# A change to a kernel

A Trainium2 kernel in Tile for eight cores. Each change is traced through the code before it is run; then its result is given, and at the end why.

## The inputs

From the reference program:

~~~python
kernel_name = 'mk_sandwich_d1_jaxref_r4_343e3b'
_drawn_inputs = setup_float32
def setup_float32(seed: int=0):
    np.random.seed(seed)
    _w = jnp.asarray
    def _L0_attn_setup():
        import jax, jax.numpy as jnp
        import numpy as np
        H = 16
        G = 4
        THETA = 10000.0
        def _rope(x, cos, sin):
            x0 = x[..., ::2]
            x1 = x[..., 1::2]
            r0 = x0 * cos - x1 * sin
            r1 = x0 * sin + x1 * cos
            return jnp.stack([r0, r1], axis=-1).reshape(x.shape)
        key = jax.random.key(0)
        ks = jax.random.split(key, 5)
        B, S, D = (2, 512, 256)
        return {'x': jax.random.normal(ks[0], (B, S, D), jnp.float32), 'Wq': jax.random.normal(ks[1], (D, D), jnp.float32) * 0.02, 'Wk': jax.random.normal(ks[2], (D, D // G), jnp.float32) * 0.02, 'Wv': jax.random.normal(ks[3], (D, D // G), jnp.float32) * 0.02, 'Wo': jax.random.normal(ks[4], (D, D), jnp.float32) * 0.02}
    _L0_attn_in = _L0_attn_setup()
    def _L0_ffn_setup():
        import jax, jax.numpy as jnp
        import numpy as np
        THRESH_FACTOR = 0.7
        def ternary_quantize(w):
            delta = THRESH_FACTOR * jnp.mean(jnp.abs(w))
            return jnp.where(w > delta, 1.0, jnp.where(w < -delta, -1.0, 0.0)).astype(w.dtype)
        key = jax.random.key(0)
        k1, k2, k3 = jax.random.split(key, 3)
        B, S, D_IN, D_OUT = (8, 1024, 256, 256)
        inp = {'input': jax.random.normal(k1, (B, S, D_IN), dtype=jnp.float32), 'weight': jax.random.normal(k2, (D_OUT, D_IN), dtype=jnp.float32) * (1.0 / np.sqrt(D_IN)), 'alpha': jnp.ones((1,), dtype=jnp.float32), 'bias': jax.random.normal(k3, (D_OUT,), dtype=jnp.float32) * (1.0 / np.sqrt(D_IN))}
        return inp
    _L0_ffn_in = _L0_ffn_setup()
    _d = {'L0_attn_x': _L0_attn_in['x'], 'L0_attn_Wq': _L0_attn_in['Wq'], 'L0_attn_Wk': _L0_attn_in['Wk'], 'L0_attn_Wv': _L0_attn_in['Wv'], 'L0_attn_Wo': _L0_attn_in['Wo'], 'L0_ffn_weight': _L0_ffn_in['weight'], 'L0_ffn_alpha': _L0_ffn_in['alpha'], 'L0_ffn_bias': _L0_ffn_in['bias']}
    _x0 = _d['L0_attn_x']
    _d['L0_attn_x'] = jax.random.normal(jax.random.fold_in(jax.random.key(0), 1), (8, 1024, 256), dtype=_x0.dtype)
    del _x0
    return _d
def setup_float32(seed=0):
    import zlib
    import numpy as np
    out = dict(_drawn_inputs(seed))
    spreads = {}
    factors = {'L0_attn_Wq': 3.738, 'L0_attn_Wk': 3.697, 'L0_ffn_bias': 8.0}
    for name, (base, spread) in spreads.items():
        noise = np.random.default_rng([zlib.crc32(name.encode()), seed]).standard_normal(out[name].shape)
        drawn = base * np.exp(spread * noise) if base else spread * noise
        out[name] = jnp.asarray(drawn.astype(out[name].dtype))
    for name, factor in factors.items():
        out[name] = (out[name] * factor).astype(out[name].dtype)
    return out
def setup_inputs():
    return {k: jnp.asarray(v).astype(jnp.bfloat16) for k, v in setup_float32(0).items()}
~~~

## The kernel

This version passes the check below.

~~~python
import numpy as np
import ml_dtypes
from concourse import mybir
B, S, D = 8, 1024, 256
H, G, HKV, HD = 16, 4, 4, 16
NT = 8
CHUNKS = [(0, 2), (2, 6), (6, 7), (7, 8)]
LAG = 2
AF = mybir.ActivationFunctionType
ALU = mybir.AluOpType
AX = mybir.AxisListType
def input_shard_spec():
    return {"L0_attn_x": (("core_a", "core_b", "hbm"), None, None)}
def _tables():
    inv = (1.0 / np.power(np.float32(10000.0), np.arange(0, D, 2, dtype=np.float32) / np.float32(D))).astype(np.float32)
    tok = np.arange(S).reshape(128, NT).T.reshape(-1)
    ang = (tok.astype(np.float32)[:, None] * inv[None, :]).astype(np.float32).astype(np.float64)
    cos, sin = np.cos(ang), np.sin(ang)
    sign = np.where(np.arange(HD) % 2 == 0, -1.0, 1.0)
    q = np.zeros((128, HKV, S))
    for g in range(HKV):
        for hh in range(G):
            f = (g * G + hh) * (HD // 2) + np.arange(HD) // 2
            q[hh * 32:hh * 32 + 16, g] = cos[:, f].T
            q[hh * 32 + 16:hh * 32 + 32, g] = (sin[:, f] * sign[None, :]).T
    k = np.zeros((128, S))
    f = np.arange(HD) // 2
    for g in range(HKV):
        k[g * 16:g * 16 + 16] = cos[:, f].T
        k[64 + g * 16:64 + g * 16 + 16] = (sin[:, f] * sign[None, :]).T
    rep = np.zeros((128, HKV, 128))
    for g in range(HKV):
        for c in range(128):
            rep[g * 16 + c % 16, g, c] = 1.0
            rep[64 + g * 16 + c % 16, g, c] = 1.0
    bf = ml_dtypes.bfloat16
    return q.astype(bf), k.astype(bf), rep.astype(bf), np.eye(128).astype(bf)
def kernel(tc, ins, outs):
    nc = tc.nc
    bf, f32 = mybir.dt.bfloat16, mybir.dt.float32
    qtab_np, ktab_np, rep_np, id_np = _tables()
    qtab_d = nc.inline_tensor(qtab_np, name="qtab")
    ktab_d = nc.inline_tensor(ktab_np, name="ktab")
    rep_d = nc.inline_tensor(rep_np, name="rep")
    id_d = nc.inline_tensor(id_np, name="ident")
    x_d = ins["L0_attn_x"]
    out_d = outs[0]
    groups = [list(range(8))]
    ET = mybir.EngineType
    PE, DVE, ACT, POOL = ET.PE, ET.DVE, ET.Activation, ET.Pool
    import contextlib
    with contextlib.ExitStack() as es:
        cst = es.enter_context(tc.sbuf_pool(name="cst", bufs=1))
        wk = es.enter_context(tc.sbuf_pool(name="wk", bufs=4))
        pp = es.enter_context(tc.sbuf_pool(name="pp", bufs=7))
        sp = es.enter_context(tc.psum_pool(name="sp", bufs=2))
        avp = es.enter_context(tc.psum_pool(name="avp", bufs=1))
        mp = es.enter_context(tc.psum_pool(name="mp", bufs=1))
        x_sb = cst.tile([128, NT, D], bf, name="x_sb")
        xv = x_d[0].rearrange("(p t) d -> p t d", p=128)
        ident = cst.tile([128, 128], bf, name="ident")
        wk_raw = cst.tile([128, 2, 64], bf, name="wk_raw")
        wq_raw = cst.tile([128, 2, D], bf, name="wq_raw")
        ktab = cst.tile([128, S], bf, name="ktab_sb")
        rep = cst.tile([128, HKV, 128], bf, name="rep_sb")
        qtab = cst.tile([128, HKV, S], bf, name="qtab_sb")
        wv = cst.tile([128, 2, 64], bf, name="wv")
        wo = cst.tile([128, 2, D], bf, name="wo")
        fw = cst.tile([128, 2, D], bf, name="fw")
        bias = cst.tile([128, D], bf, name="bias")
        alpha = cst.tile([128, 1], bf, name="alpha")
        warm = cst.tile([128, 1], f32, name="warm")
        eps = cst.tile([128, 1], f32, name="eps")
        nc.vector.memset(eps[:], 1e-5)
        def wview(k):
            return ins[k][:, :].rearrange("(j p) n -> p j n", p=128)
        c0 = CHUNKS[0][1] * 128
        nc.scalar.dma_start(out=wk_raw[:], in_=wview("L0_attn_Wk"))
        nc.scalar.dma_start(out=wq_raw[:], in_=wview("L0_attn_Wq"))
        nc.scalar.activation(warm[:], eps[:], AF.Sqrt)
        nc.gpsimd.dma_start(out=ident[:], in_=id_d[:])
        nc.sync.dma_start(out=x_sb[:, 0:2], in_=xv[:, 0:2])
        nc.sync.dma_start(out=x_sb[:, 2:4], in_=xv[:, 2:4])
        nc.sync.dma_start(out=ktab[:], in_=ktab_d[:])
        nc.sync.dma_start(out=rep[:], in_=rep_d[:])
        nc.sync.dma_start(out=qtab[:, 0, 0:c0], in_=qtab_d[:, 0, 0:c0])
        nc.sync.dma_start(out=x_sb[:, 4:6], in_=xv[:, 4:6])
        nc.sync.dma_start(out=x_sb[:, 6:8], in_=xv[:, 6:8])
        nc.sync.dma_start(out=wv[:], in_=wview("L0_attn_Wv"))
        nc.sync.dma_start(out=qtab[:, 1:, 0:c0], in_=qtab_d[:, 1:, 0:c0])
        nc.sync.dma_start(out=qtab[:, :, c0:], in_=qtab_d[:, :, c0:])
        nc.sync.dma_start(out=wo[:], in_=wview("L0_attn_Wo"))
        nc.sync.dma_start(out=fw[:], in_=wview("L0_ffn_weight"))
        nc.sync.dma_start(out=bias[:], in_=ins["L0_ffn_bias"][None, :].to_broadcast([128, D]))
        nc.sync.dma_start(out=alpha[:], in_=ins["L0_ffn_alpha"][None, :].to_broadcast([128, 1]))
        nhalf = cst.tile([128, 8], f32, name="nhalf")
        nc.vector.memset(nhalf[:], -0.5)
        vext = cst.tile([128, NT, HKV, 17], bf, name="vext")
        nc.vector.memset(vext[:, :, :, 16:17], 1.0)
        onesm = cst.tile([128, 128], f32, name="onesm")
        nc.vector.memset(onesm[:], 0.7 / (D * D))
        wkk = cst.tile([128, 2, 2, 64], bf, name="wkk")
        wqq = [cst.tile([128, 2, G, 2, HD], bf, name=f"wqq{g}") for g in range(HKV)]
        def stack_k():
            nc.gpsimd.tensor_copy(wkk[:, :, 0], wk_raw[:])
            for e in range(2):
                nc.gpsimd.tensor_copy(wkk[:, :, 1].rearrange("p j (c e) -> p j c e", e=2)[:, :, :, e],
                                      wk_raw[:].rearrange("p j (c e) -> p j c e", e=2)[:, :, :, 1 - e])
        def stack_q(g):
            for j in range(2):
                wq_v = wq_raw[:, j, g * 64:(g + 1) * 64].rearrange("p (h c) -> p h c", c=HD)
                nc.gpsimd.tensor_copy(wqq[g][:, j, :, 0], wq_v)
                for e in range(2):
                    nc.gpsimd.tensor_copy(wqq[g][:, j, :, 1].rearrange("p h (c e) -> p h c e", e=2)[:, :, :, e],
                                          wq_v.rearrange("p h (c e) -> p h c e", e=2)[:, :, :, 1 - e])
        xnT = cst.tile([128, 2, S], bf, name="xnT")
        krep = cst.tile([128, HKV, S], bf, name="krep")
        qrot = cst.tile([128, HKV, S], bf, name="qrot")
        def bank(big, dt, shape):
            n = int(np.prod(shape))
            per = 512 if dt == f32 else 1024
            if big == 2:
                t = avp.tile([128, per], dt, name="av")
            elif big:
                t = sp.tile([128, 3 * per], dt, name="s_ps")
            else:
                t = mp.tile([128, per], dt, name="m_ps")
            v = t[:, 0:n]
            if len(shape) == 2:
                v = v.rearrange("p (a b) -> p a b", a=shape[0])
            if len(shape) == 3:
                v = v.rearrange("p (a b c) -> p a b c", a=shape[0], b=shape[1])
            return v
        sd0 = []
        def rstd_act(mv, n, nm):
            sd = wk.tile([128, n], f32, name=f"sd{nm}")
            nc.scalar.activation(sd[:], mv[:, :, 1], AF.Sqrt, bias=eps[:, 0:1])
            sd0.append(sd)
            r = wk.tile([128, n], f32, name=f"r{nm}")
            nc.vector.reciprocal(r[:], sd[:])
            return r
        def rstd_pool(mv, n, nm):
            ve = wk.tile([128, n], f32, name=f"ve{nm}")
            nc.gpsimd.tensor_scalar(ve[:], mv[:, :, 1], 1e-5, 1.0, ALU.add, ALU.mult)
            r = wk.tile([128, n], f32, name=f"rp{nm}")
            nc.gpsimd.tensor_tensor(r[:], ve[:], nhalf[:, 0:n], ALU.pow)
            return r
        def stats(srcs, nm):
            n = len(srcs)
            st = wk.tile([128, n, 6], f32, name=f"st_{nm}")
            mv = wk.tile([128, n, 2], f32, name=f"mv_{nm}")
            for i, s in enumerate(srcs):
                nc.vector.bn_stats(st[:, i], s)
            for i, s in enumerate(srcs):
                nc.vector.bn_aggr(mv[:, i], st[:, i])
            return mv
        def q_proj(g, t0, t1, big=False):
            n = (t1 - t0) * 128
            cs = slice(t0 * 128, t1 * 128)
            q_ps = bank(big, f32, [n])
            for j in range(2):
                nc.tensor.matmul(q_ps, lhsT=wqq[g][:, j].rearrange("p h a c -> p (h a c)"),
                                 rhs=xnT[:, j, cs], start=j == 0, stop=j == 1)
            nc.vector.tensor_tensor(qrot[:, g, cs], q_ps, qtab[:, g, cs], ALU.mult)
        kp = cst.tile([128, S], bf, name="kp")
        def k_rep(g, t0, t1, act, big):
            cs = slice(t0 * 128, t1 * 128)
            kr_ps = bank(big, f32, [(t1 - t0) * 128])
            nc.tensor.matmul(kr_ps, lhsT=rep[:, g], rhs=kp[:, cs], start=True, stop=True)
            if act:
                nc.scalar.copy(krep[:, g, cs], kr_ps)
            else:
                nc.vector.tensor_copy(krep[:, g, cs], kr_ps)
        def v_proj(t0, n):
            v_ps = bank(2, f32, [n, 64])
            for i in range(n):
                t = t0 + i
                for j in range(2):
                    nc.tensor.matmul(v_ps[:, i], lhsT=xnT[:, j, t * 128:(t + 1) * 128], rhs=wv[:, j], start=j == 0, stop=j == 1)
            nc.vector.tensor_copy(vext[:, t0:t0 + n, :, 0:16], v_ps.rearrange("p t (g c) -> p t g c", g=HKV))
        xc = cst.tile([128, NT, D], f32, name="xc")
        mvs = {}
        fr = {}
        FB = {0: 1, 2: 0, 4: 2, 6: 0}
        def f_stats(t0):
            mv = stats([x_sb[:, t0 + i] for i in range(2)], f"x{t0}")
            for i in range(2):
                mvs[t0 + i] = mv[:, i, 0:1]
            fr[t0] = rstd_act(mv, 2, f"x{t0}") if t0 == 0 else rstd_pool(mv, 2, f"x{t0}")
        def f_norm(t0):
            xT_ps = bank(FB[t0], bf, [2, 256])
            for i in range(2):
                t = t0 + i
                xn = wk.tile([128, D], bf, name="xn")
                nc.vector.tensor_scalar(xn[:], x_sb[:, t], mvs[t], fr[t0][:, i:i + 1], ALU.subtract, ALU.mult)
                for j in range(2):
                    nc.tensor.transpose(xT_ps[:, j, i * 128:(i + 1) * 128], xn[:, j * 128:(j + 1) * 128], ident[:])
            fr[t0] = xT_ps
        def f_copy(t0):
            nc.vector.tensor_copy(xnT[:, :, t0 * 128:(t0 + 2) * 128], fr[t0])
        def f_k(t0):
            cs = slice(t0 * 128, (t0 + 2) * 128)
            k_ps = bank(2 if t0 == 0 else FB[t0], f32, [256])
            for j in range(2):
                nc.tensor.matmul(k_ps, lhsT=wkk[:, j].rearrange("p a c -> p (a c)"), rhs=xnT[:, j, cs], start=j == 0, stop=j == 1)
            nc.vector.tensor_tensor(kp[:, cs], k_ps, ktab[:, cs], ALU.mult)
        woc = cst.tile([128, 2, D], bf, name="woc")
        wT = cst.tile([128, 2, D], bf, name="wT")
        bc = cst.tile([128, D], f32, name="bc")
        def centre(dst, src, nm):
            n = src.shape[1]
            sm = wk.tile([128, n], f32, name=f"sm{nm}")
            nc.vector.tensor_reduce(sm[:], src, axis=AX.X, op=ALU.add)
            nc.vector.tensor_scalar(sm[:], sm[:], 1.0 / D, None, ALU.mult)
            for j in range(n):
                nc.vector.tensor_scalar(dst[:, j], src[:, j], sm[:, j:j + 1], None, ALU.subtract)
        def ternary():
            rs = wk.tile([128, 1], f32, name="rs")
            nc.vector.tensor_reduce(rs[:], fw[:].rearrange("p a b -> p (a b)"), axis=AX.X, op=ALU.add, apply_absolute_value=True)
            d_ps = bank(False, f32, [1])
            nc.tensor.matmul(d_ps, lhsT=onesm[:], rhs=rs[:], start=True, stop=True)
            dl = wk.tile([128, 2], f32, name="dl")
            nc.vector.tensor_copy(dl[:, 0:1], d_ps)
            nc.vector.tensor_scalar(dl[:, 1:2], d_ps, -1.0, None, ALU.mult)
            al = wk.tile([128, 1], f32, name="al")
            nc.vector.tensor_copy(al[:], alpha[:])
            ta = wk.tile([128, 2, D], bf, name="ta")
            tb = wk.tile([128, 2, D], bf, name="tb")
            nc.vector.tensor_scalar(ta[:], fw[:], dl[:, 0:1], al[:, 0:1], ALU.is_gt, ALU.mult)
            nc.vector.tensor_scalar(tb[:], fw[:], dl[:, 1:2], al[:, 0:1], ALU.is_lt, ALU.mult)
            nc.vector.tensor_tensor(ta[:], ta[:], tb[:], ALU.subtract)
            w_ps = bank(False, bf, [2, D])
            for jo in range(2):
                for ji in range(2):
                    nc.tensor.transpose(w_ps[:, ji, jo * 128:(jo + 1) * 128], ta[:, jo, ji * 128:(ji + 1) * 128], ident[:])
            wt = wk.tile([128, 2, D], bf, name="wt")
            nc.vector.tensor_copy(wt[:], w_ps)
            centre(wT, wt[:], "t")
        res = cst.tile([128, NT, D], bf, name="res")
        on = cst.tile([128, NT, D], bf, name="on")
        items = []
        group_of = {}
        for ci, (t0, t1) in enumerate(CHUNKS):
            kpb = 4 // (t1 - t0)
            gps = [(0, 1), (2, 3)] if ci == 0 else [(g,) for g in range(HKV)]
            for gp in gps:
                for k0 in range(0, NT, kpb):
                    for g in gp:
                        for h in range(G):
                            items.append((ci, g, h, list(range(k0, k0 + kpb))))
                for g in gp:
                    group_of[ci, g] = gp
        batches = [items[i:i + 3] for i in range(0, len(items), 3)]
        live = {}
        def scores(b):
            its = batches[b]
            s_ps = sp.tile([128, 3, 512], f32, name="s_ps")
            for k in range(4):
                for i, (ci, g, h, ks) in enumerate(its):
                    t0, t1 = CHUNKS[ci]
                    n = (t1 - t0) * 128
                    if k < len(ks):
                        nc.tensor.matmul(s_ps[:, i, k * n:(k + 1) * n], lhsT=krep[32 * h:32 * h + 32, g, ks[k] * 128:(ks[k] + 1) * 128],
                                         rhs=qrot[32 * h:32 * h + 32, g, t0 * 128:t1 * 128], start=True, stop=True)
            live[b] = s_ps
        def expo(b):
            p_sb = pp.tile([128, 3, 512], bf, name="p_sb")
            m = len(batches[b])
            nc.scalar.activation(p_sb[:, 0:m], live[b][:, 0:m], AF.Exp, scale=1.0 / 16.0)
            live[b] = p_sb
        avs = {}
        def opens(b, i):
            ci, g, h, ks = batches[b][i]
            return h == 0 and ks[0] == 0 and g == group_of[ci, g][0]
        def av(b, i):
            ci, g, h, ks = batches[b][i]
            gp = group_of[ci, g]
            t0, t1 = CHUNKS[ci]
            nq = t1 - t0
            nh = G * len(gp)
            hh = (g - gp[0]) * G + h
            n = nq * 128
            if opens(b, i):
                avs[ci, gp] = avp.tile([128, 512], f32, name="av")
            avv = avs[ci, gp][:, 0:nq * nh * 17].rearrange("p (t h c) -> p t h c", t=nq, h=nh)
            for k, kt in enumerate(ks):
                for q in range(nq):
                    first = kt == 0 and hh == 0 and q == 0
                    last = kt == NT - 1 and hh == nh - 1 and q == nq - 1
                    nc.tensor.matmul(avv[:, q, hh], lhsT=live[b][:, i, k * n + q * 128:k * n + (q + 1) * 128], rhs=vext[:, kt, g],
                                     start=first, stop=last, skip_group_check=True)
            if last:
                rc = wk.tile([128, nq, nh, 1], f32, name=f"rc{nq}")
                nc.vector.reciprocal(rc[:], avv[:, :, :, 16:17])
                nc.vector.tensor_tensor(on[:, t0:t1, gp[0] * 64:(gp[-1] + 1) * 64].rearrange("p t (h c) -> p t h c", h=nh),
                                        avv[:, :, :, 0:16], rc[:].to_broadcast([128, nq, nh, 16]), ALU.mult)
        def post(t, n, big, part=None):
            rstd = rstd_act if big else rstd_pool
            st = {}
            ts = range(n)
            def s1():
                onT = wk.tile([128, n, 2, 128], bf, name=f"onT{n}")
                o_ps = bank(big, bf, [n, 2, 128])
                for i in ts:
                    for j in range(2):
                        nc.tensor.transpose(o_ps[:, i, j], on[:, t + i, j * 128:(j + 1) * 128], ident[:])
                nc.vector.tensor_copy(onT[:], o_ps)
                st["onT"] = onT
            def s2():
                y_ps = bank(big, f32, [n, D])
                for i in ts:
                    for j in range(2):
                        nc.tensor.matmul(y_ps[:, i], lhsT=st["onT"][:, i, j], rhs=woc[:, j], start=j == 0, stop=j == 1)
                mv = stats([y_ps[:, i] for i in ts], f"y{n}")
                r = rstd(mv, n, f"y{n}")
                st["xb"] = wk.tile([128, n, D], bf, name=f"xb{n}")
                st["x1"] = wk.tile([128, n, D], f32, name=f"x1{n}")
                for i in ts:
                    nc.vector.scalar_tensor_tensor(st["xb"][:, i], y_ps[:, i], r[:, i:i + 1], xc[:, t + i], ALU.mult, ALU.add)
                for i in ts:
                    nc.vector.scalar_tensor_tensor(st["x1"][:, i], y_ps[:, i], r[:, i:i + 1], x_sb[:, t + i], ALU.mult, ALU.add)
            def s3():
                t_ps = bank(big, bf, [n, 2, 128])
                for i in ts:
                    for j in range(2):
                        nc.tensor.transpose(t_ps[:, i, j], st["xb"][:, i, j * 128:(j + 1) * 128], ident[:])
                xT = wk.tile([128, n, 2, 128], bf, name=f"xT{n}")
                nc.vector.tensor_copy(xT[:], t_ps)
                st["xT"] = xT
                mv = stats([st["xb"][:, i] for i in ts], f"w{n}")
                st["r2"] = rstd(mv, n, f"w{n}")
            def s4():
                z_ps = bank(big, f32, [n, D])
                for i in ts:
                    for j in range(2):
                        nc.tensor.matmul(z_ps[:, i], lhsT=st["xT"][:, i, j], rhs=wT[:, j], start=j == 0, stop=j == 1)
                z = wk.tile([128, n, D], f32, name=f"z{n}")
                for i in ts:
                    nc.vector.scalar_tensor_tensor(z[:, i], z_ps[:, i], st["r2"][:, i:i + 1], bc[:], ALU.mult, ALU.add)
                mv = stats([z[:, i] for i in ts], f"z{n}")
                r = rstd(mv, n, f"z{n}")
                for i in ts:
                    nc.vector.scalar_tensor_tensor(res[:, t + i], z[:, i], r[:, i:i + 1], st["x1"][:, i], ALU.mult, ALU.add)
            return [s1, s2, s3, s4]
        def send(t0, t1):
            n = (t1 - t0) * D
            ev = cst.tile([128, 8, n], bf, name=f"ev{t0}")
            src = res[:, t0:t1].rearrange("p t d -> p (t d)")
            with tc.collective(replica_groups=groups, shared_outs=[ev[:]], sems=1) as cc:
                (recv,) = cc.sems
                inc = cc.remote_dma_broadcast_einops(ev[:], src, remote_sem=recv, repeat="R p f -> S p R f")
                cc.wait_inc(recv, inc, acquire=[ev[:]])
            ov = out_d.rearrange("r (p t) d -> p r t d", p=128)
            nc.sync.dma_start(out=ov[:, :, t0:t1], in_=ev[:].rearrange("p r (t d) -> p r t d", d=D))
        nb = len(batches)
        start_of = {}
        for b, its in enumerate(batches):
            for ci, g, h, ks in its:
                start_of.setdefault((ci, g), b)
        bg = {}
        def at(b, fn):
            bg.setdefault(min(max(b, 0), nb - 1), []).append(fn)
        bb = 4
        for g in range(2, HKV):
            at(bb, lambda g=g: q_proj(g, *CHUNKS[0]))
            at(bb, lambda g=g: k_rep(g, 0, 4, False, False))
            at(bb + 1, lambda g=g: k_rep(g, 4, 8, False, False))
            bb += 2
        for g in range(HKV):
            at(bb, lambda g=g: q_proj(g, *CHUNKS[1]))
            bb += 1
        at(bb, lambda: centre(woc, wo[:], "o"))
        bb += 1
        at(bb, ternary)
        bb += 2
        at(bb, lambda: centre(bc[:, None], bias[:, None], "b"))
        for g in range(HKV):
            at(bb, lambda g=g: q_proj(g, 6, 8))
            bb += 1
        for ci in range(len(CHUNKS) - 1):
            t0, t1 = CHUNKS[ci]
            b0 = start_of[ci + 1, 0] + LAG + 2
            for t in range(t0, t1, 2):
                sts = post(t, min(2, t1 - t), False)
                for off, s in zip((0, 1, 3, 4), sts):
                    at(b0 + off, s)
                b0 += 5
            at(b0, lambda t0=t0, t1=t1: send(t0, t1))
        with tc.manual_schedule(engines={PE, DVE, ACT, POOL}):
            stack_k()
            stack_q(0)
            f_stats(0)
            nc.scalar.activation(warm[:], sd0[0][:, 0:1], AF.Exp)
            f_norm(0)
            stack_q(1)
            f_stats(2)
            f_copy(0)
            f_stats(4)
            f_k(0)
            q_proj(0, *CHUNKS[0])
            k_rep(0, 0, 2, True, True)
            q_proj(1, *CHUNKS[0])
            f_norm(2)
            k_rep(1, 0, 2, False, 2)
            scores(0)
            expo(0)
            f_norm(4)
            f_copy(2)
            scores(1)
            expo(1)
            f_stats(6)
            f_k(2)
            f_copy(4)
            k_rep(0, 2, 4, False, False)
            f_k(4)
            k_rep(1, 2, 4, False, False)
            scores(2)
            expo(2)
            f_norm(6)
            k_rep(0, 4, 6, False, 2)
            f_copy(6)
            k_rep(1, 4, 6, False, 2)
            scores(3)
            expo(3)
            f_k(6)
            v_proj(0, 4)
            k_rep(0, 6, 8, False, False)
            k_rep(1, 6, 8, False, False)
            v_proj(4, 4)
            for g in range(2, HKV):
                stack_q(g)
        tc.no_sync_barrier()
        for t in range(NT):
            nc.gpsimd.tensor_scalar(xc[:, t], x_sb[:, t], mvs[t], 1.0, ALU.subtract, ALU.mult)
        queue = []
        done_av = 0
        for b in range(3, nb + LAG + 1):
            if 3 <= b < nb - 1:
                scores(b + 1)
            if 3 < b < nb:
                expo(b)
            if b == nb - 1:
                nc.scalar.activation(warm[:], live[b][:, 0, 0:1], AF.Sqrt)
            while done_av < min(nb, b - (LAG if b < nb - 4 else 1) + 1):
                queue += [(done_av, i) for i in range(len(batches[done_av]))]
                done_av += 1
            while queue:
                qb, qi = queue[0]
                if opens(qb, qi) and qb == b - LAG and 0 < qb < nb - 8:
                    break
                queue.pop(0)
                av(qb, qi)
            for fn in bg.get(b, []):
                fn()
        t0, t1 = CHUNKS[-1]
        for s in post(t0, t1 - t0, True):
            s()
        send(t0, t1)
~~~

## The check

Each version is built for the chip and then run in the instruction-level simulator with its race detector on. The run must end, and the outputs must be finite and agree with the reference within bounds. A version can fail by a data race, a semaphore race, a deadlock, NaN or inf, wrong values, a read of memory that it has not written, or a refusal by the build. The simulator fills memory that was never written with NaN and refuses most reads of bytes that still belong to an earlier tile. Tile gives a tile its slot at its first write; tiles of one tag take their slots in the order in which the code first writes them, while other ready work may be reordered; a deadlock over slots is found when the kernel is built.

## Change 1, to the kernel above

~~~diff
--- before.py
+++ after.py
@@ -4,8 +4,8 @@
 B, S, D = 8, 1024, 256
 H, G, HKV, HD = 16, 4, 4, 16
 NT = 8
-CHUNKS = [(0, 2), (2, 6), (6, 7), (7, 8)]
-LAG = 2
+CHUNKS = [(0, 2), (2, 4), (4, 6), (6, 7), (7, 8)]
+LAG = 1
 AF = mybir.ActivationFunctionType
 ALU = mybir.AluOpType
 AX = mybir.AxisListType
@@ -187,23 +187,37 @@
             for i in range(2):
                 mvs[t0 + i] = mv[:, i, 0:1]
             fr[t0] = rstd_act(mv, 2, f"x{t0}") if t0 == 0 else rstd_pool(mv, 2, f"x{t0}")
-        def f_norm(t0):
-            xT_ps = bank(FB[t0], bf, [2, 256])
+        def f_xn(t0):
+            fr[t0] = [fr[t0]]
             for i in range(2):
                 t = t0 + i
                 xn = wk.tile([128, D], bf, name="xn")
-                nc.vector.tensor_scalar(xn[:], x_sb[:, t], mvs[t], fr[t0][:, i:i + 1], ALU.subtract, ALU.mult)
+                nc.vector.tensor_scalar(xn[:], x_sb[:, t], mvs[t], fr[t0][0][:, i:i + 1], ALU.subtract, ALU.mult)
+                fr[t0].append(xn)
+        def f_tr(t0):
+            xT_ps = bank(FB[t0], bf, [2, 256])
+            for i in range(2):
                 for j in range(2):
-                    nc.tensor.transpose(xT_ps[:, j, i * 128:(i + 1) * 128], xn[:, j * 128:(j + 1) * 128], ident[:])
+                    nc.tensor.transpose(xT_ps[:, j, i * 128:(i + 1) * 128], fr[t0][1 + i][:, j * 128:(j + 1) * 128], ident[:])
             fr[t0] = xT_ps
         def f_copy(t0):
             nc.vector.tensor_copy(xnT[:, :, t0 * 128:(t0 + 2) * 128], fr[t0])
-        def f_k(t0):
+        def f_kmm(t0):
             cs = slice(t0 * 128, (t0 + 2) * 128)
             k_ps = bank(2 if t0 == 0 else FB[t0], f32, [256])
             for j in range(2):
                 nc.tensor.matmul(k_ps, lhsT=wkk[:, j].rearrange("p a c -> p (a c)"), rhs=xnT[:, j, cs], start=j == 0, stop=j == 1)
-            nc.vector.tensor_tensor(kp[:, cs], k_ps, ktab[:, cs], ALU.mult)
+            fr[t0] = k_ps
+        def f_kmul(t0):
+            cs = slice(t0 * 128, (t0 + 2) * 128)
+            nc.vector.tensor_tensor(kp[:, cs], fr[t0], ktab[:, cs], ALU.mult)
+        def k_rep2(t0, where):
+            cs = slice(t0 * 128, (t0 + 2) * 128)
+            kr_ps = bank(where, f32, [2, 256])
+            for g in range(2):
+                nc.tensor.matmul(kr_ps[:, g], lhsT=rep[:, g], rhs=kp[:, cs], start=True, stop=True)
+            for g in range(2):
+                nc.vector.tensor_copy(krep[:, g, cs], kr_ps[:, g])
         woc = cst.tile([128, 2, D], bf, name="woc")
         wT = cst.tile([128, 2, D], bf, name="wT")
         bc = cst.tile([128, D], f32, name="bc")
@@ -214,6 +228,7 @@
             nc.vector.tensor_scalar(sm[:], sm[:], 1.0 / D, None, ALU.mult)
             for j in range(n):
                 nc.vector.tensor_scalar(dst[:, j], src[:, j], sm[:, j:j + 1], None, ALU.subtract)
+        tern = []
         def ternary():
             rs = wk.tile([128, 1], f32, name="rs")
             nc.vector.tensor_reduce(rs[:], fw[:].rearrange("p a b -> p (a b)"), axis=AX.X, op=ALU.add, apply_absolute_value=True)
@@ -229,6 +244,9 @@
             nc.vector.tensor_scalar(ta[:], fw[:], dl[:, 0:1], al[:, 0:1], ALU.is_gt, ALU.mult)
             nc.vector.tensor_scalar(tb[:], fw[:], dl[:, 1:2], al[:, 0:1], ALU.is_lt, ALU.mult)
             nc.vector.tensor_tensor(ta[:], ta[:], tb[:], ALU.subtract)
+            tern.append(ta)
+        def ternary2():
+            ta = tern[0]
             w_ps = bank(False, bf, [2, D])
             for jo in range(2):
                 for ji in range(2):
@@ -250,7 +268,7 @@
                             items.append((ci, g, h, list(range(k0, k0 + kpb))))
                 for g in gp:
                     group_of[ci, g] = gp
-        batches = [items[i:i + 3] for i in range(0, len(items), 3)]
+        batches = [items[0:3], items[3:6], items[6:8]] + [items[i:i + 3] for i in range(8, len(items), 3)]
         live = {}
         def scores(b):
             its = batches[b]
@@ -306,11 +324,14 @@
                         nc.tensor.transpose(o_ps[:, i, j], on[:, t + i, j * 128:(j + 1) * 128], ident[:])
                 nc.vector.tensor_copy(onT[:], o_ps)
                 st["onT"] = onT
-            def s2():
-                y_ps = bank(big, f32, [n, D])
-                for i in ts:
-                    for j in range(2):
-                        nc.tensor.matmul(y_ps[:, i], lhsT=st["onT"][:, i, j], rhs=woc[:, j], start=j == 0, stop=j == 1)
+            def s2(i):
+                if i == 0:
+                    st["y"] = bank(big, f32, [n, D])
+                y_ps = st["y"]
+                for j in range(2):
+                    nc.tensor.matmul(y_ps[:, i], lhsT=st["onT"][:, i, j], rhs=woc[:, j], start=j == 0, stop=j == 1)
+                if i < n - 1:
+                    return
                 mv = stats([y_ps[:, i] for i in ts], f"y{n}")
                 r = rstd(mv, n, f"y{n}")
                 st["xb"] = wk.tile([128, n, D], bf, name=f"xb{n}")
@@ -329,11 +350,14 @@
                 st["xT"] = xT
                 mv = stats([st["xb"][:, i] for i in ts], f"w{n}")
                 st["r2"] = rstd(mv, n, f"w{n}")
-            def s4():
-                z_ps = bank(big, f32, [n, D])
-                for i in ts:
-                    for j in range(2):
-                        nc.tensor.matmul(z_ps[:, i], lhsT=st["xT"][:, i, j], rhs=wT[:, j], start=j == 0, stop=j == 1)
+            def s4(i):
+                if i == 0:
+                    st["z"] = bank(big, f32, [n, D])
+                z_ps = st["z"]
+                for j in range(2):
+                    nc.tensor.matmul(z_ps[:, i], lhsT=st["xT"][:, i, j], rhs=wT[:, j], start=j == 0, stop=j == 1)
+                if i < n - 1:
+                    return
                 z = wk.tile([128, n, D], f32, name=f"z{n}")
                 for i in ts:
                     nc.vector.scalar_tensor_tensor(z[:, i], z_ps[:, i], st["r2"][:, i:i + 1], bc[:], ALU.mult, ALU.add)
@@ -341,7 +365,49 @@
                 r = rstd(mv, n, f"z{n}")
                 for i in ts:
                     nc.vector.scalar_tensor_tensor(res[:, t + i], z[:, i], r[:, i:i + 1], st["x1"][:, i], ALU.mult, ALU.add)
-            return [s1, s2, s3, s4]
+            return [s1] + [lambda i=i: s2(i) for i in ts] + [s3] + [lambda i=i: s4(i) for i in ts]
+        lst = {}
+        def last_early(t):
+            o_ps = bank(0, bf, [128])
+            nc.tensor.transpose(o_ps, on[:, t, 0:128], ident[:])
+            lst["T"] = wk.tile([128, 2, 128], bf, name="onTl")
+            nc.vector.tensor_copy(lst["T"][:, 0], o_ps)
+        def rstd_sq(src, nm):
+            junk = wk.tile([128, D], bf, name="junk")
+            ss = wk.tile([128, 1], f32, name=f"ss{nm}")
+            nc.scalar.activation(junk[:], src, AF.Square, accum_out=ss[:])
+            sd = wk.tile([128, 1], f32, name=f"sl{nm}")
+            nc.scalar.activation(sd[:], ss[:], AF.Sqrt, bias=eps[:, 0:1], scale=1.0 / D)
+            r = wk.tile([128, 1], f32, name=f"rl{nm}")
+            nc.vector.reciprocal(r[:], sd[:])
+            return r
+        def last_y0():
+            lst["y"] = bank(1, f32, [D])
+            nc.tensor.matmul(lst["y"], lhsT=lst["T"][:, 0], rhs=woc[:, 0], start=True, stop=False)
+        def last(t):
+            o_ps = bank(0, bf, [128])
+            nc.tensor.transpose(o_ps, on[:, t, 128:256], ident[:])
+            nc.vector.tensor_copy(lst["T"][:, 1], o_ps)
+            y_ps = lst["y"]
+            nc.tensor.matmul(y_ps, lhsT=lst["T"][:, 1], rhs=woc[:, 1], start=False, stop=True)
+            r = rstd_sq(y_ps, "y")
+            xb = wk.tile([128, D], bf, name="xbl")
+            nc.vector.scalar_tensor_tensor(xb[:], y_ps, r[:, 0:1], xc[:, t], ALU.mult, ALU.add)
+            t_ps = bank(0, bf, [2, 128])
+            for j in range(2):
+                nc.tensor.transpose(t_ps[:, j], xb[:, j * 128:(j + 1) * 128], ident[:])
+            xT = wk.tile([128, 2, 128], bf, name="xTl")
+            nc.vector.tensor_copy(xT[:], t_ps)
+            r2 = rstd_sq(xb[:], "w")
+            z_ps = bank(1, f32, [D])
+            for j in range(2):
+                nc.tensor.matmul(z_ps, lhsT=xT[:, j], rhs=wT[:, j], start=j == 0, stop=j == 1)
+            x1 = wk.tile([128, D], f32, name="x1l")
+            nc.vector.scalar_tensor_tensor(x1[:], y_ps, r[:, 0:1], x_sb[:, t], ALU.mult, ALU.add)
+            z = wk.tile([128, D], f32, name="zl")
+            nc.vector.scalar_tensor_tensor(z[:], z_ps, r2[:, 0:1], bc[:], ALU.mult, ALU.add)
+            r = rstd_sq(z[:], "z")
+            nc.vector.scalar_tensor_tensor(res[:, t], z[:], r[:, 0:1], x1[:], ALU.mult, ALU.add)
         def send(t0, t1):
             n = (t1 - t0) * D
             ev = cst.tile([128, 8, n], bf, name=f"ev{t0}")
@@ -360,99 +426,104 @@
         bg = {}
         def at(b, fn):
             bg.setdefault(min(max(b, 0), nb - 1), []).append(fn)
-        bb = 4
-        for g in range(2, HKV):
-            at(bb, lambda g=g: q_proj(g, *CHUNKS[0]))
-            at(bb, lambda g=g: k_rep(g, 0, 4, False, False))
-            at(bb + 1, lambda g=g: k_rep(g, 4, 8, False, False))
-            bb += 2
-        for g in range(HKV):
-            at(bb, lambda g=g: q_proj(g, *CHUNKS[1]))
-            bb += 1
-        at(bb, lambda: centre(woc, wo[:], "o"))
-        bb += 1
-        at(bb, ternary)
-        bb += 2
-        at(bb, lambda: centre(bc[:, None], bias[:, None], "b"))
-        for g in range(HKV):
-            at(bb, lambda g=g: q_proj(g, 6, 8))
-            bb += 1
+        for i, fn in enumerate([
+            lambda: q_proj(2, 0, 2), lambda: k_rep(2, 0, 4, False, False), lambda: k_rep(2, 4, 8, False, False),
+            lambda: q_proj(3, 0, 2), lambda: k_rep(3, 0, 4, False, False), lambda: k_rep(3, 4, 8, False, False),
+            lambda: q_proj(0, 2, 4), lambda: q_proj(1, 2, 4), ternary, lambda: q_proj(2, 2, 4), lambda: q_proj(3, 2, 4), ternary2,
+        ]):
+            at(4 + i + (i > 8), fn)
+        at(7, lambda: centre(woc, wo[:], "o"))
+        at(9, lambda: centre(bc[:, None], bias[:, None], "b"))
+        qs = [(g, t0) for t0 in (4, 6) for g in range(HKV)]
+        for i, (g, t0) in enumerate(qs):
+            at(start_of[1, 0] + (1, 2, 4, 7, 8, 9, 11, 15)[i], lambda g=g, t0=t0: q_proj(g, t0, t0 + 2))
         for ci in range(len(CHUNKS) - 1):
             t0, t1 = CHUNKS[ci]
+            n = t1 - t0
             b0 = start_of[ci + 1, 0] + LAG + 2
-            for t in range(t0, t1, 2):
-                sts = post(t, min(2, t1 - t), False)
-                for off, s in zip((0, 1, 3, 4), sts):
-                    at(b0 + off, s)
-                b0 += 5
-            at(b0, lambda t0=t0, t1=t1: send(t0, t1))
-        with tc.manual_schedule(engines={PE, DVE, ACT, POOL}):
-            stack_k()
-            stack_q(0)
-            f_stats(0)
-            nc.scalar.activation(warm[:], sd0[0][:, 0:1], AF.Exp)
-            f_norm(0)
-            stack_q(1)
-            f_stats(2)
-            f_copy(0)
-            f_stats(4)
-            f_k(0)
-            q_proj(0, *CHUNKS[0])
-            k_rep(0, 0, 2, True, True)
-            q_proj(1, *CHUNKS[0])
-            f_norm(2)
-            k_rep(1, 0, 2, False, 2)
-            scores(0)
-            expo(0)
-            f_norm(4)
-            f_copy(2)
-            scores(1)
-            expo(1)
-            f_stats(6)
-            f_k(2)
-            f_copy(4)
-            k_rep(0, 2, 4, False, False)
-            f_k(4)
-            k_rep(1, 2, 4, False, False)
-            scores(2)
-            expo(2)
-            f_norm(6)
-            k_rep(0, 4, 6, False, 2)
-            f_copy(6)
-            k_rep(1, 4, 6, False, 2)
-            scores(3)
-            expo(3)
-            f_k(6)
-            v_proj(0, 4)
-            k_rep(0, 6, 8, False, False)
-            k_rep(1, 6, 8, False, False)
-            v_proj(4, 4)
-            for g in range(2, HKV):
-                stack_q(g)
-        tc.no_sync_barrier()
-        for t in range(NT):
-            nc.gpsimd.tensor_scalar(xc[:, t], x_sb[:, t], mvs[t], 1.0, ALU.subtract, ALU.mult)
-        queue = []
-        done_av = 0
-        for b in range(3, nb + LAG + 1):
-            if 3 <= b < nb - 1:
-                scores(b + 1)
-            if 3 < b < nb:
-                expo(b)
-            if b == nb - 1:
-                nc.scalar.activation(warm[:], live[b][:, 0, 0:1], AF.Sqrt)
-            while done_av < min(nb, b - (LAG if b < nb - 4 else 1) + 1):
-                queue += [(done_av, i) for i in range(len(batches[done_av]))]
-                done_av += 1
-            while queue:
-                qb, qi = queue[0]
-                if opens(qb, qi) and qb == b - LAG and 0 < qb < nb - 8:
-                    break
-                queue.pop(0)
+            offs = (0, 2, 3, 7, 9, 10, 13) if n == 2 else (0, 1, 4, 5, 7)
+            for off, s in zip(offs, post(t0, n, False)):
+                at(b0 + off, s)
+            at(b0 + offs[-1], lambda t0=t0, t1=t1: send(t0, t1))
+        tl = CHUNKS[-1][0]
+        at(start_of[len(CHUNKS) - 1, 2] + LAG + 2, lambda: last_early(tl))
+        with tc.manual_schedule(engines={PE}):
+            with tc.manual_schedule(engines={DVE, ACT, POOL}):
+                stack_k()
+                stack_q(0)
+                f_stats(0)
+                nc.scalar.activation(warm[:], sd0[0][:, 0:1], AF.Exp)
+                f_xn(0)
+                f_tr(0)
+                stack_q(1)
+                f_stats(2)
+                f_copy(0)
+                f_kmm(0)
+                q_proj(0, 0, 2)
+                f_stats(4)
+                f_kmul(0)
+                k_rep(0, 0, 2, True, True)
+                f_xn(2)
+                k_rep(1, 0, 2, False, 2)
+                q_proj(1, 0, 2)
+                scores(0)
+                expo(0)
+                f_tr(2)
+                f_xn(4)
+                scores(1)
+                expo(1)
+                f_copy(2)
+                f_kmm(2)
+                f_stats(6)
+                f_tr(4)
+                f_kmul(2)
+                f_copy(4)
+                k_rep2(2, 0)
+                f_kmm(4)
+                scores(2)
+                expo(2)
+                f_kmul(4)
+                f_xn(6)
+                k_rep2(4, 2)
+                f_tr(6)
+                scores(3)
+                expo(3)
+                f_copy(6)
+                v_proj(0, 4)
+                f_kmm(6)
+                f_kmul(6)
+                k_rep2(6, 0)
+                v_proj(4, 4)
+                for g in range(2, HKV):
+                    stack_q(g)
+            tc.no_sync_barrier()
+            for t in range(NT):
+                nc.gpsimd.tensor_scalar(xc[:, t], x_sb[:, t], mvs[t], 1.0, ALU.subtract, ALU.mult)
+            queue = []
+            done_av = 0
+            for b in range(3, nb):
+                if b < nb - 1:
+                    scores(b + 1)
+                if b > 3:
+                    expo(b)
+                if b == nb - 1:
+                    nc.scalar.activation(warm[:], live[b][:, 0, 0:1], AF.Sqrt)
+                while done_av <= b - LAG:
+                    queue += [(done_av, i) for i in range(len(batches[done_av]))]
+                    done_av += 1
+                npop = 0
+                while queue:
+                    qb, qi = queue[0]
+                    if (opens(qb, qi) and qb == b - LAG and 0 < qb) or npop >= 5:
+                        break
+                    queue.pop(0)
+                    npop += 1
+                    av(qb, qi)
+                for fn in bg.get(b, []):
+                    fn()
+            last_y0()
+            queue += [(nb - 1, i) for i in range(len(batches[nb - 1]))]
+            for qb, qi in queue:
                 av(qb, qi)
-            for fn in bg.get(b, []):
-                fn()
-        t0, t1 = CHUNKS[-1]
-        for s in post(t0, t1 - t0, True):
-            s()
-        send(t0, t1)
+            last(tl)
+        send(tl, tl + 1)
~~~

### Trace

1. Hunks in diff order.
   - `CHUNKS` becomes five chunks and `LAG` 1.
   - `f_norm` splits into `f_xn` (tag `xn`) and `f_tr` (bank by `FB`). `f_k` splits into `f_kmm`/`f_kmul`. `k_rep2` puts two groups in one bank.
   - `ternary` splits, with `ta` carried in `tern`.
   - `batches` gets a two-item batch 2.
   - `s2` and `s4` run per token tile and hold the `m_ps` bank between calls.
   - `last_early`, `rstd_sq`, `last_y0` and `last` replace the final `post`, with new `wk` tags.
   - The `at` schedule gets new numbers. PE stays in manual order over the main loop, and the queue pops at most 5 items per trip.

2. Counts. Chunks of two tiles give 64 items each (64, 64, 64) and the single-tile chunks 32 each, 256 in total. Item i ≥ 8 is in batch 3+(i-8)//3, so `nb` is 3+83 = 86 and the last batch holds items 254 and 255. `start_of` is 21, 43, 64 and 75 for chunks 1 to 4, and `start_of[4,2]` (item 240) is 80.

3. PSUM space: `sp` takes 2×3 banks, `avp` 1 and `mp` 1, which fills the 8 banks and is unchanged.

4. Prologue banks, in the order written.
   - `sp`: `f_tr(0)`, `k_rep(0,0,2)`, then scores 0 to 3. Scores 0 needs `f_copy(0)`, scores 1 the ACT copy, scores 2 `expo(0)`, scores 3 `expo(1)`. All are earlier in the code.
   - `mp`: q_proj 0, q_proj 1, `f_tr(2)`, `f_kmm(2)`, `k_rep2(2,0)`, `f_tr(6)`, `f_kmm(6)`, `k_rep2(6,0)`. Before each one stands the previous reader: `f_copy(2)` precedes `f_kmm(2)`, and `f_kmul(2)` precedes `k_rep2(2,0)`.
   - `avp`: `f_kmm(0)`, `k_rep(1,0,2)`, `f_tr(4)`, `f_kmm(4)`, `k_rep2(4,2)`, `v_proj(0,4)`, `v_proj(4,4)`. `f_kmul(0)`, `f_copy(4)` and `f_kmul(4)` are in place.
   
   With every release earlier in program order, four engines in that order form no cycle.

5. Does `fr` ever hold the wrong object? The sequence is stats, list, transpose bank, k bank. `f_copy(t0)` comes before `f_kmm(t0)` for 0, 2, 4 and 6, so each reader finds its own stage. Tag `xn` has 4 slots and no more than two pairs live: `f_tr(0)` precedes `f_xn(4)`, and `f_tr(2)` precedes `f_xn(4)` and `f_xn(6)`.

6. `k_rep2`: two `start=True` matmuls to columns 0-255 and 256-511 of one bank. The second clears the first's written bits. The Trainium skill's PSUM page says that clears bits and not data, and the first product is already complete with nothing left to add. Values survive.

7. Do scores read unwritten `krep`? Batches 0 to 2 are items 0-7: groups 0 and 1, k tiles 0 and 1, written by the two `k_rep` calls. Batch 3 (items 8-10) needs tiles 2 and 3 of group 0: `k_rep2(2, 0)` precedes it. Batch 4 follows the whole prologue. Item 32, the first of group 2, is in batch 11, scored at b=10. q_proj(2) is at 4, q_proj(3) at 7, and the last `k_rep(3,4,8)` at 9. Chunk 1 queries are at 10, 11, 14 and 15, before `scores(21)` at b=20. The later ones, at 22, 23, 25, 28, 29, 30, 32 and 36, precede `scores(43)` at b=42.

8. Suspicion: with PE in code order, another `m_ps` writer between `s2(0)` and `s2(1)` would wait for a bank that only a later PE instruction can free.
   - Chunk 0: b0=24, so s1 24, s2 26 and 27, s3 31, s4 33 and 34, send 37. Queries fall at 25, 28, 29, 30, 32 and 36; none at 26, 27, 33 or 34.
   - Chunk 1: b0=46, pairs 48/49 and 55/56. Chunk 2: b0=67, pairs 69/70 and 76/77; chunk 3's s1 is at 78.
   - Chunk 3, n=1: 78, 79, 82, 83, send 85; each stage finishes in one call. `last_early` at 83 is appended after s4, whose bank is read in that same call.
   
   `ternary` at 12 ends its `d_ps` there, and `ternary2` runs at 16. No writer lands inside a held interval.

9. Does the pop limit let `on` be read too soon? At b=3 the queue has 8, pops 5; b=4 leaves 1; b=5 empties it. Chunk 0's item 63 (batch 21) is popped at b=22, s1 at 24. Item 127 is in batch 42, reachable at 43, s1 at 46. Item 191 is popped at 65, s1 at 67.
   
   Tail run: b=65 leaves 192 and 193; 66 and 67 empty it; 68 stops at 200; 69 leaves 205; 70 leaves 208; 71 and 72 empty; 73 leaves 216 and 217; 74 and 75 empty, so 223 is done at 75, before s1 at 78. b=76 stops at 224; 77 leaves 229; 78 leaves 232; 79 and 80 empty; 81 pops 239 and leaves 240 and 241. Groups 0 and 1 of the last chunk are complete at 81, so `last_early` at 83 reads written columns 0:128. b=84 stops at 248; 85 pops 248 to 252; the tail loop takes 253, 254 and 255. All 256 items occur once, and `last` follows them.

10. `avp` and `p_sb`: every group's last `av` and its `rc`/`on` ops precede the next `opens`. The backlog is at most about two batches against 7 `p_sb` slots.

11. Tail operands. `last_y0` opens an `s_ps` slot after `scores(85)`, taking the one freed by `expo(84)`. `z_ps` takes the other, freed by `expo(85)` and the warm read. `x1` reads `y_ps` after `z_ps` is written; the slots differ, so `y_ps` is intact. No other matmul writes y's bank between its start and its stop. `lst["T"][:, 0]` is written at 83 and `[:, 1]` inside `last`. Each VectorE op has at most one PSUM input.

12. Is the variance right without a mean? `woc`, `wT` and `bc` have their row means removed by `centre`, and `xc` subtracts `mvs`. y, xb and z thus have mean near zero, and `scale=1.0 / D` with eps yields the variance. `accum_out` is f32, so no low-precision sum arises.

13. SBUF bytes per partition. `cst`: about 98,750 (32,768 of it `ev`, the same total for any split). `pp`: 21,504. One `wk` copy: 7,168 + 3,584 + 4,096 new + 3,072 + 512 + about 2,080 small = 20,512, times 4 = 82,048. Total about 202,300 of about 212,800, more than 10 KB free.

14. Nested `manual_schedule`, the barrier within it and `tc.collective` inside PE's manual order are builder behaviour that the printed lines do not decide. `send` keeps its shape: own `ev` and own semaphore per chunk, five instead of four.

15. Weighing: no certain fault was met. The riskiest new access is the `m_ps` bank held from `s2(0)` to `s2(1)`, closed by the offsets `(1, 2, 4, 7, 8, 9, 11, 15)`, which miss 26, 27, 33 and 34. Next is `last_early`, closed by item 239 at b=81. The forecast is a pass; a deadlock would be the likeliest miss.

Verdict before the run: it passes the check (chance of passing: 79 in 100).

### Result

The version passed the check.

## Why change 1 passed

A near version deadlocked:

~~~text
concourse.bass_interp.DeadlockException: Deadlock detected!
Tile m_ps_1237 (needed by I-1238, InstMatmult from kernel.py::162) is waiting for a slot of tag 'm_ps' (without tag= or offset=, a tile's tag is its name) of pool 'mp' (bufs=1); all of that tag's slots are held by m_ps_1204.
If the tiles on a line above must be live at the same time, raise bufs= for their tag or give some of them another tag.
Core 0, ins I-1239, InstMatmult from kernel.py::162 deadlocked waiting for instruction I-1238, InstMatmult from kernel.py::162 to start in instruction I-1239
[cut]
~~~

From that version to this one:

~~~diff
--- before.py
+++ after.py
@@ -437,5 +437,5 @@
         qs = [(g, t0) for t0 in (4, 6) for g in range(HKV)]
         for i, (g, t0) in enumerate(qs):
-            at(start_of[1, 0] + 2 * i + 1, lambda g=g, t0=t0: q_proj(g, t0, t0 + 2))
+            at(start_of[1, 0] + (1, 2, 4, 7, 8, 9, 11, 15)[i], lambda g=g, t0=t0: q_proj(g, t0, t0 + 2))
         for ci in range(len(CHUNKS) - 1):
             t0, t1 = CHUNKS[ci]
~~~

The change splits `s2` and `s4` into one call per token tile, so the single `m_ps` slot (`mp`, `bufs=1`) now stays held between two entries of `bg`. For chunk 0, `start_of[1, 0]` is 21 and `b0` is 24, so the held pairs run at b=26/27 and 33/34. `st["z"]` is freed only by the VectorE reads in `s4(1)`, after its matmuls. PE is in code order, so any other `m_ps` writer placed between the pair waits for a slot that cannot be freed before a later PE instruction has run.

The offsets `(1, 2, 4, 7, 8, 9, 11, 15)` put the query projections at 22, 23, 25, 28, 29, 30, 32 and 36, outside both pairs. The near version's `2 * i + 1` gave 22, 24, ..., 34, 36. At 24 and 26 `q_proj` is registered before `post`, so it runs before the bank is taken. At 34 the same registration order puts `q_proj(2, 6, 8)` before `s4(1)` but after `s4(0)` at 33. The message fits: `m_ps_1237`, needed by a matmul, waits while `m_ps_1204` holds the only slot. Counted from the diff's hunk headers, line 162 is the matmul in `q_proj`, so the waiting tile is a `q_ps`. The message does not name the holder's function, but 34 is the only trip at which a `q_proj` runs inside a held pair, so the holder is the `z_ps` that `s4(0)` took at 33.

The deciding rule comes from the code (one slot, PE order) and the message. The kernel before change 1 allocated, filled and read each of these banks inside one call of `s2` or `s4`.

On a chip. No chip run of this version is shown, and a pass in the simulator leaves that open.

The trace in hindsight. The forecast was right. Step 8 decided it: it recounted the held pairs 26/27 and 33/34 and tested the eight offsets against them, which is the conflict the near version met at 34. One false detail is in step 11: z's slot is "freed by expo(85) and the warm read". `expo(b)` has already set `live[b] = p_sb`, so the warm activation reads `p_sb` and only `expo(85)` frees that PSUM slot; the conclusion stands. Step 14 rested on builder behaviour not printed; the pass settles in this build and simulator that the nested schedule, the barrier and the five sends work. The batch, pop and `start_of` counts recompute as stated.

To carry over. When a stage holding the only slot of a PSUM tag is split over several scheduled calls with PE in code order, list every other user of that tag by trip, and by registration order within a trip, and check that none falls between the first call and the one that frees the slot.
